# A change to a kernel

A Trainium2 kernel in raw Bass. Each change is traced through the code before it is run; then its result is given, and at the end why.

## The inputs

From the reference program:

~~~python
kernel_name = 'mk_adaln_d1_jaxref_r4_48d38d'
~~~

The reference program's inputs, by name, type and shape:

~~~text
L0_attn_x: float32 [4, 1024, 256]
L0_attn_w_qkv: float32 [768, 256]
L0_attn_b_qkv: float32 [768]
L0_attn_w_o: float32 [256, 256]
L0_attn_b_o: float32 [256]
L0_ffn_gate_weight: float32 [32, 256]
L0_ffn_e_score_correction_bias: float32 [32]
L0_ffn_experts_gate_up: float32 [32, 256, 256]
L0_ffn_experts_down: float32 [32, 256, 128]
L0_ffn_shared_gate_w: float32 [256, 256]
L0_ffn_shared_up_w: float32 [256, 256]
L0_ffn_shared_down_w: float32 [256, 256]
L0_c: float32 [4, 256]
L0_wmod: float32 [256, 1536]
~~~

## The kernel

This version passes the check below. Parts that the changes do not touch are left out, as marked.

~~~python
from contextlib import ExitStack
import concourse.bass as bass
from concourse import mybir
from concourse.alu_op_type import AluOpType as ALU
ACT = mybir.ActivationFunctionType
F32 = mybir.dt.float32
BF16 = mybir.dt.bfloat16
I32 = mybir.dt.int32
AX = mybir.AxisListType
P = 128
B, S, D = 4, 1024, 256
H, HD = 16, 16
T = B * S
KC = D // P
CH = 512
TPC = CH // P
CPB = S // CH
LN_EPS = 1e-5
# ... lines 19 to 27 stand in the diff
EPG = E // GROUPS
INTER = 128
SHARED = 256
# ... lines 31 to 34 left out
CAP = T + P
LIST_ROWS = E * CAP + E * P
TARGET = D + E
ROW = D + 2 * E
# ... lines 39 to 45 left out
    def __init__(self, eng, sem, base=0):
        self.eng, self.sem, self.count, self.links = eng, sem, base, 0
    def link(self, instruction):
        instruction.then_inc(self.sem, 1)
        self.count = self.count + 1
        self.links += 1
        self.eng.wait_ge(self.sem, self.count)
# ... lines 53 to 58 left out
        self.count = start + (end - first) * links
# ... lines 60 to 75 left out
def projection_phase(nc, env):
    NCH = B * CPB
    QKT = 2 * KC
    NARROW = 2 * D
    WIDE = 4 * D
    with ExitStack() as ctx:
        def sb(name, shape, dt):
            return ctx.enter_context(nc.sbuf_tensor(name, shape, dt))
        xin = sb("xin", [P, 2, TPC, D], F32)
# ... lines 85 to 95 left out
        parts = sb("parts", [P, QKT, 3, CH], BF16)
# ... lines 97 to 104 left out
        psT = ctx.enter_context(nc.psum_tensor("psT", [P, KC, CH], F32))
        psQK = ctx.enter_context(nc.psum_tensor("psQK", [P, QKT, CH], F32))
        psV = ctx.enter_context(nc.psum_tensor("psV", [P, 2, 2, D], F32))
# ... lines 108 to 172 left out
        def _(dve):
            LN_LINKS = 8
            def norm(c, b, u):
                chain = Chain(dve, ch, LN_LINKS * c)
                dve.wait_ge(x_in[u], 16 * (b + 1))
                for i in range(TPC):
                    ins = nc.vector.bn_stats(stats[:, u, i], xin[:, u, i])
# ... lines 180 to 215 left out
            def values(c, b, u):
                if isinstance(c, int) and c == 0:
                    dve.wait_ge(bv_in, 16)
                for n in range(2):
                    dve.wait_ge(v_done, 2 * c + n + 1)
                    if n == 0:
                        wait(dve, v_stored[u], 16 * NG * b)
                    nc.vector.tensor_tensor(
                        vst[:, u, 2 * n:2 * n + 2, :, 0:HD], psV[:, n].rearrange("p i (h d) -> p i h d", h=H),
                        env.bv_bc[:].rearrange("p (h d) -> p h d", h=H).unsqueeze(1).to_broadcast([P, 2, H, HD]),
                        ALU.add).then_inc(v_ok, 1)
# ... lines 227 to 288 left out
        def _(pe):
            def turn(c, u):
                pe.wait_ge(normed, c + 1)
                wait(pe, modulated, KC * c)
                for k in range(KC):
                    for i in range(TPC):
                        mm = nc.tensor.transpose(psT[:, k, i * P:(i + 1) * P], xhat[:, u, i, k * P:(k + 1) * P],
                                                 env.ident[:])
                    mm.then_inc(turned, 1)
            def queries_keys(c, u):
                pe.wait_ge(modulated, KC * (c + 1))
                for j in range(QKT):
# ... lines 301 to 303 left out
                    for k in range(KC):
                        mm = nc.tensor.matmul(psQK[:, j], env.wqkv[:, j // KC, k, (j % KC) * P:(j % KC) * P + P],
                                              hT[:, u, k], start=(k == 0), stop=(k == KC - 1))
                    mm.then_inc(qk_done, 1)
            def modulation():
                pe.wait_ge(silu, 1)
                pe.wait_ge(wmod_c_in, 16)
                for n in range(2):
                    for m in range(KC):
                        for k in range(KC):
                            at = (n * KC + m) * B
                            last = nc.tensor.matmul(psQK[:, 0, at:at + B],
# ... lines 316 to 319 left out
                for n in range(2):
                    for k in range(KC):
                        last = nc.tensor.matmul(psV[0:B, n].rearrange("b i d -> b (i d)"), scT[:, k],
# ... lines 323 to 325 left out
            def values(c, u):
                if isinstance(c, int) and c == 0:
                    pe.wait_ge(rows_ok, 1)
                for n in range(2):
                    wait(pe, v_ok, 2 * (c - 1) + n + 1)
                    for i in range(2):
                        for k in range(KC):
                            mm = nc.tensor.matmul(psV[:, n, i], hT[:, u, k, (2 * n + i) * P:(2 * n + i + 1) * P],
                                                  env.wqkv[:, 2, k, :], start=(k == 0), stop=(k == KC - 1))
                    mm.then_inc(v_done, 1)
# ... lines 336 to 346 left out
def attention_phase(nc, env):
    QH = S // 512
    STEPS = QH * KT
# ... lines 350 to 362 stand in the diff
        den = sb("den", [HG * HD, S // HD], F32)
        inverse = sb("inverse", [HG * HD, S // HD], F32)
        spare_to = sb("spare_to", [P, E, E], I32)
        piece_max = sb("piece_max", [P, HG * KT, 2], F32)
        row_max = sb("row_max", [P, HG * KT], F32)
        neg_max = sb("neg_max", [P, HG * KT], BF16)
        neg_max_t = sb("neg_max_t", [P, HG * KT], BF16)
        psE = ctx.enter_context(nc.psum_tensor("psE", [P, 2, 2, 512], F32))
        psM = ctx.enter_context(nc.psum_tensor("psM", [P, RING, 512], F32))
        psO = ctx.enter_context(nc.psum_tensor("psO", [P, 512], F32))
        (ones_ok, scored, exp_ok, summed, piece_done, piece_read, max_ready, max_stored, max_there, o_read,
         o_stored, den_in, inverted, inv_stored, ch) = (
            env.sem("att_" + n) for n in ("ones_ok", "scored", "exp_ok", "summed", "piece_done", "piece_read",
                                          "max_ready", "max_stored", "max_there", "o_read", "o_stored", "den_in", "inverted", "inv_stored",
                                          "chain"))
        loaded = [env.sem(f"att_loaded{g}") for g in range(NG)]
        pads_built, spare_in, const_in = (env.sem("att_" + n) for n in ("pads_built", "spare_in", "const_in"))
        def over_batches(eng, body):
            body(0, False)
# ... lines 382 to 399 stand in the diff
                sp.wait_ge(max_ready, group + 1)
# ... lines 401 to 408 stand in the diff
                    at = 2 * HD * j
                    sp.dma_start(env.o_d[bass.ds(b, 1), g * HG + j].rearrange("o r d a -> (o d) r a"),
                                 o_sb[at:at + HD]).then_inc(o_stored, 16)
                    sp.dma_start(env.den_d[bass.ds(b, 1), g, j], o_sb[at + HD:at + HD + 1]).then_inc(o_stored, 16)
            def load_sums(b, g):
                sp.wait_ge(o_stored, 16 * 2 * HG * (b * NG + g + 1))
                sp.dma_start(den[:], env.den_d[bass.ds(b, 1), g].rearrange("o j r a -> (o j r) a")).then_inc(den_in, 16)
# ... lines 416 to 419 left out
            def body(b, last):
                for g in range(NG):
                    first = isinstance(b, int) and b == 0 and g == 0
                    before = (b, g - 1) if g else (b - 1, NG - 1)
                    if not first:
                        load_sums(*before)
                        store_inverse(*before)
                    if not (last and g == NG - 1):
                        put_max(b * NG + g + 1, (g + 1) % NG)
                    if not last:
# ... lines 430 to 435 stand in the diff
            for to, of in ((env.wo, env.woT), (env.gate_w, env.gateT), (env.wsg, env.wsgT), (env.wsd, env.wsdT)):
                sp.dma_start(to[:], of.rearrange("(k p) n -> p k n", p=P)).then_inc(const_in, 16)
            sp.dma_start(env.bo_bc[:], env.bo_d.to_broadcast([P, D])).then_inc(const_in, 16)
            sp.dma_start(env.ebias[:], env.ebias_d.to_broadcast([P, E])).then_inc(const_in, 16)
# ... lines 440 to 451 left out
        def _(pool):
# ... lines 453 to 455 left out
            nc.gpsimd.iota(spare_to[:], [[P, E], [0, E]], base=T * TOPK + E * P, channel_multiplier=1
                           ).then_inc(pads_built, 1)
        @block.vector
        def _(dve):
# ... lines 460 to 466 stand in the diff
                dve.wait_ge(piece_read, PIECES * (group + 1))
                chain.link(nc.vector.tensor_tensor(row_max[:], piece_max[:, :, 0], piece_max[:, :, 1], ALU.max))
                chain.link(nc.vector.tensor_scalar(neg_max[:], row_max[:], -1.0, None, ALU.mult))
                wait(dve, max_stored, 4 * 16 * group)
                nc.vector.transpose(neg_max_t[:], neg_max[:]).then_inc(max_ready, 1)
            def invert(group):
                dve.wait_ge(den_in, 16 * (group + 1))
                wait(dve, inv_stored, 16 * group)
                nc.vector.reciprocal(inverse[:], den[:]).then_inc(inverted, 1)
            def body(b, last):
                for g in range(NG):
                    group = b * NG + g
                    more = not (last and g == NG - 1)
                    for n in range(PIECES):
                        if more:
                            piece_maximum(group + 1, n)
                        if n == PIECES * 3 // 4 and not (isinstance(group, int) and group == 0):
                            invert(group - 1)
# ... lines 485 to 491 stand in the diff
            over_batches(dve, body)
            invert(NGR - 1)
        @block.scalar
        def _(act):
            def copy_out(b, g, qh):
                act.wait_ge(summed, STEPS * (b * NG + g) + KT * (qh + 1))
                if qh == 0:
                    wait(act, o_stored, 16 * 2 * HG * (b * NG + g))
# ... lines 500 to 517 left out
            copy_out(B - 1, NG - 1, 1)
        @block.tensor
        def _(pe):
# ... lines 521 to 537 stand in the diff
                pe.wait_ge(exp_ok, 2 * (STEPS * group + s) + 2)
# ... lines 539 to 551 stand in the diff
                        share = (s + AHEAD) % STEPS
                        pieces = [] if last and to >= NG else list(pieces_of(share))
                        if pieces and share == 0:
                            pe.wait_ge(loaded[to % NG], 16 * LOADS * (b + 1 + to // NG))
# ... lines 556 to 559 left out
                        for n in pieces[1:2]:
                            piece(b * NG + to, to % NG, n)
                        if s:
                            weighted_values(group, g, s - 1)
                        elif not (isinstance(b, int) and b == 0 and g == 0):
# ... lines 565 to 571 stand in the diff
            pe.wait_ge(loaded[1], 16 * LOADS)
            for share in range(AHEAD):
                for n in pieces_of(share):
# ... lines 575 to 577 left out
def scatter_chunk(nc, env, u):
    for i in range(TPC):
        for j in range(TOPK):
            nc.gpsimd.indirect_dma_start(
                env.lists[:, :], bass.IndirectOffsetOnAxis(ap=env.slot6[:, u, i, j:j + 1], axis=0),
                env.rows[:, u, i, :], None).then_inc(env.scattered[u], 16)
# ... lines 584 to 589 stand in the diff
        def ps(name, shape, dt=F32):
            return ctx.enter_context(nc.psum_tensor(name, shape, dt))
# ... lines 592 to 597 stand in the diff
        stats = sb("stats2", [P, TPC, 6])
        mean, diff, var, std, rstd, newton, wsum, wrec, tok6 = (sb(n, [P, TPC]) for n in (
# ... lines 600 to 614 stand in the diff
        past = sb("past", [P, 2, WORD, E])
        past_n = sb("past_n", [P, 2, E])
        tile_no, tile_e, tile_w = (sb(n, [P, 2, WORD]) for n in ("tile_no", "tile_e", "tile_w"))
# ... lines 618 to 621 left out
        psX = ps("psX", [P, TPC, D])
        psT = ps("psT2", [P, KC, CH])
        psGP = ps("psGP", [P, 3 * TPC * E])
        psGU = ps("psGU", [P, 3, CH])
# ... lines 626 to 636 stand in the diff
        x_d = env.x.rearrange("(c i p) d -> c p i d", i=TPC, p=P)
        LOADS = 2 * KC + 1
# ... lines 639 to 644 left out
        def none_before(c):
            return isinstance(c, int) and c == 0
        @block.sync
        def _(sp):
# ... lines 649 to 659 left out
            def body(b, last):
                for u in range(CPB):
                    c = b * CPB + u
                    load(c, b, u)
                    part = bass.ds(c * (E // NCH), E // NCH)
# ... lines 665 to 670 left out
        @block.gpsimd
        def _(pool):
# ... lines 673 to 681 stand in the diff
                g.memset(shift_w[:, k:k + 1], float(1 << (EBITS * k))).then_inc(consts, 1)
# ... lines 683 to 703 stand in the diff
            a = nc.scalar
            def front(c, b, u):
# ... lines 706 to 729 left out
                    copy_rows(c, b, u)
            over_batches(act, body)
# ... lines 732 to 738 stand in the diff
                return ap.to_broadcast([P, *shape])
            def scale_out(b):
                wait(dve, projected, CPB * b)
                ga = env.modb[:, bass.ds(b, 1), 0, :]
                v.tensor_tensor(wo_g[:], wo[:], bc(ga, KC, D), ALU.mult)
                v.tensor_tensor(bo_g[:].unsqueeze(1), bo_bc[:].unsqueeze(1), ga, ALU.mult).then_inc(wo_ok, 1)
                dve.wait_ge(wo_ok, b + 1)
            def scale_shared(b):
                v.tensor_tensor(wsd_g[:], wsd[:], bc(env.modb[:, bass.ds(b, 1), 3, :], KC, D),
                                ALU.mult).then_inc(wsd_ok, 1)
# ... lines 749 to 756 stand in the diff
                v.tensor_copy(mean[:, 0:1], bo_bc[:, 0:1])
                for i in range(TPC):
                    ins_ = v.bn_stats(stats[:, i], tile(i))
                link(ins_)
# ... lines 761 to 763 left out
                for i in range(TPC):
                    ins_ = v.tensor_scalar(xhat[:, i], tile(i), mean[:, i:i + 1], rstd[:, i:i + 1], ALU.subtract,
                                           ALU.mult)
                link(ins_)
                link(v.tensor_tensor(xhat[:], xhat[:], bc(env.modb[:, bass.ds(b, 1), 2, :], TPC, D), ALU.mult))
                wait(dve, turned, KC * (c - 1))
                wait(dve, rows_ok, c - 1)
# ... lines 771 to 804 stand in the diff
                link(v.tensor_tensor(chosen[:], sc[:, u], sel[:], ALU.mult))
                link(v.tensor_reduce(wsum[:], chosen[:], AX.X, ALU.add))
                link(v.tensor_scalar(wsum[:], wsum[:], 1e-20, None, ALU.add))
                link(v.reciprocal(wrec[:], wsum[:]))
                wait(dve, scattered[u], 16 * TPC * TOPK * b)
                v.scalar_tensor_tensor(out=rows[:, u, :, D:TARGET], in0=chosen[:], scalar=ROUTED_SCALE,
                                       in1=bc(wrec[:].unsqueeze(2), TPC, E), op0=ALU.mult, op1=ALU.mult)
# ... lines 812 to 827 stand in the diff
                    dve.wait_ge(silu_ok, SC * c + m + 1)
                    dve.wait_ge(gu_done, 2 * (SC * c + m) + 2)
                    if m == 0:
                        wait(dve, y_done, c)
                    v.tensor_tensor(act_s[:, m], psGU[:, BANK["u", m]], silu[:, m], ALU.mult).then_inc(a_ok, 1)
            def add_shared(c):
# ... lines 834 to 842 stand in the diff
                    c = b * CPB + u
                    if u == 0:
                        scale_out(b)
                    front(c, b, u)
                    if not none_before(c):
                        add_shared(c - 1)
                        route(c - 1, b - 1 + u, (u + 1) % 2)
# ... lines 850 to 863 stand in the diff
            link(v.tensor_tensor(past[:], bc(need_cum[:].unsqueeze(1).unsqueeze(1), 2, WORD, E),
                                 bc(tile_no[:].unsqueeze(3), 2, WORD, E), ALU.is_le))
            v.tensor_reduce(tile_e[:], past[:], AX.X, ALU.add)
            link(v.tensor_tensor(past_n[:], past[:, :, WORD - 1], bc(need_f[:].unsqueeze(1), 2, E), ALU.mult))
# ... lines 868 to 874 left out
            with nc.allow_low_precision(reason="whole numbers below 2 ** 20"):
                v.tensor_reduce(table[:, :, 1], tile_w[:], AX.X, ALU.add).then_inc(table_ok, 1)
        @block.tensor
        def _(pe):
            t_ = nc.tensor
# ... lines 880 to 890 stand in the diff
                wait(pe, h2T_ok, KC * c)
                for k in range(KC):
                    for i in range(TPC):
                        mm = t_.transpose(psT[:, k, i * P:(i + 1) * P], h2[:, u, i, k * P:(k + 1) * P], env.ident[:])
                    mm.then_inc(turned, 1)
            def gate(c, u):
                pe.wait_ge(h2T_ok, KC * (c + 1))
                wait(pe, sc_ok, c)
                for i in range(TPC):
                    for k in range(KC):
                        mm = t_.matmul(logits[:, i * E:(i + 1) * E], h2T[:, u, k, i * P:(i + 1) * P], gate_w[:, k],
                                       start=(k == 0), stop=(k == KC - 1))
                mm.then_inc(gated, 1)
            def shared_in(c, u):
                for m in range(SC):
                    for n, what in enumerate(("g", "u")):
# ... lines 907 to 910 left out
                        for k in range(KC):
                            mm = t_.matmul(psGU[:, BANK[what, m]],
# ... lines 913 to 915 left out
            def shared_out(c, b):
# ... lines 917 to 922 left out
                for i in range(TPC):
                    for m in range(SC):
                        mm = t_.matmul(psX[:, i], act_s[:, m, i * P:(i + 1) * P], wsd_g[:, m], start=(m == 0),
                                       stop=(m == SC - 1))
                mm.then_inc(y_done, 1)
            def place(c):
# ... lines 929 to 936 stand in the diff
                    project(c, b, u)
                    if not none_before(c):
# ... lines 939 to 947 left out
def expert_phase(nc, env, block):
    DEEP = 8
    STEPS = TILES + 3
    with ExitStack() as ctx:
        def sb(name, shape, dt=F32):
            return ctx.enter_context(nc.sbuf_tensor(name, shape, dt))
# ... lines 954 to 956 left out
        rows = sb("ex_rows", [P, DEEP, ROW])
# ... lines 958 to 960 left out
        pair = sb("ex_pair", [P, DEEP, 2], I32)
        mark = env.lists_mark
        psX, psGU, psA, psY = (ctx.enter_context(nc.psum_tensor(n, [P, 2, 512], F32)) for n in (
# ... lines 964 to 969 left out
        env.landed = scattered
# ... lines 971 to 981 left out
        def exists(t):
            return not isinstance(t, int) or 0 <= t < TILES
        def experts(eng):
            words = {}
            def expert(t, u, back):
                k, n = divmod(u - back + WORD - 1, WORD)
                if isinstance(t, int):
                    key = (t - u) // DEEP, k
                else:
                    key = "round", k
                if key not in words:
                    words[key] = eng.value_load(place[0:1, bass.ds(t - u + WORD * k, 1), 1], min_val=0,
                                                max_val=(1 << EBITS * WORD) - 1)
                return (words[key] >> (EBITS * n)) & (E - 1)
            return expert
        @block.sync
        def _(sp):
# ... lines 999 to 1005 left out
            def body(t, u):
                if exists(t):
                    row = sp.value_load(place[0:1, bass.ds(t, 1), 0], min_val=0, max_val=LIST_ROWS - P)
                    wait(sp, x_done, t - DEEP + 1)
                    wait(sp, dest_ok, t - DEEP + 1)
                    sp.dma_start(rows[:, u], env.lists[bass.ds(row, P)]).then_inc(rows_in[u], 16)
            over_steps(sp, body)
        @block.tensor
# ... lines 1014 to 1019 stand in the diff
                    for k in range(KC):
                        mm = nc.tensor.transpose(psX[:, u % 2, k * P:(k + 1) * P], rows[:, u, k * P:(k + 1) * P],
                                                 env.ident[:])
                    mm.then_inc(x_done, 1)
                if exists(t - 1):
# ... lines 1025 to 1027 left out
                    wait(pe, act_ok, t - 2)
                    for k in range(KC):
                        mm = nc.tensor.matmul(psGU[:, n, 0:2 * INTER], xT[:, n, k * P:(k + 1) * P],
# ... lines 1031 to 1036 stand in the diff
                    nc.tensor.transpose(psA[:, u % 2, 0:P], act_e[:, u % 2], env.ident[:]).then_inc(a_done, 1)
                if exists(t - 3):
                    n = (u + 1) % 2
                    e = expert(t, u, 3)
                    pe.wait_ge(a_ok, t - 2)
# ... lines 1042 to 1068 left out
        def _(dve):
            expert = experts(dve)
# ... lines 1071 to 1113 left out
def combine_phase(nc, env, block):
    WIDE = 2
    NCH = T // P // WIDE
    BUFS = 4
    with ExitStack() as ctx:
        def sb(name, shape, dt=F32):
            return ctx.enter_context(nc.sbuf_tensor(name, shape, dt))
        six = sb("six", [P, BUFS, WIDE, TOPK, D])
        result = sb("result", [P, BUFS, WIDE, D])
        added, ch = (env.sem("co_" + n) for n in ("added", "chain"))
# ... lines 1124 to 1143 left out
        def _(dve):
            chain = Chain(dve, ch)
# ... lines 1146 to 1158 left out
def declare(nc, env, ctx):
    def sb(name, shape, dt):
        return ctx.enter_context(nc.sbuf_tensor(name, shape, dt))
    def dram(name, shape, dt):
        return nc.dram_tensor(name, shape, dt).ap()
    env.sem = lambda name: ctx.enter_context(nc.semaphore(name))
    env.ident = sb("ident", [P, P], F32)
    env.modc = sb("modc", [P, 2, KC, B], F32)
    env.modb = sb("modb", [P, B, 4, D], F32)
    env.mod_d = dram("modulation", (B, 4 * D), F32)
    env.qk_parts = dram("qk_parts", (2, 3, B, KC, P, S), BF16)
    env.v_d = dram("v_values", (B, NG, P, KT, HG * 2 * HD), F32)
    env.max_d = dram("maxima", (HG * KT, P // 32, 32), BF16)
    env.o_d = dram("o_sums", (B, H, HD, HD, S // HD), F32)
    env.inv_d = dram("inverse_sums", (B, H, HD, HD, S // HD), F32)
    env.den_d = dram("sums", (B, NG, HG, HD, S // HD), F32)
    env.lists = dram("lists", (LIST_ROWS, ROW), F32)
    env.table_d = dram("tile_table", (2 * P, 2), I32)
    env.results = dram("results", (RES_ROWS, D), F32)
def declare_projection(nc, env, ctx):
    env.wqkv = ctx.enter_context(nc.sbuf_tensor("wqkv", [P, 3, KC, D], F32))
    env.bqk = ctx.enter_context(nc.sbuf_tensor("bqk", [P, 2, KC], F32))
    env.bv_bc = ctx.enter_context(nc.sbuf_tensor("bv_bc", [P, D], F32))
def declare_routing(nc, env, ctx):
    for_sb = {"wo": [P, KC, D], "wsd": [P, KC, D], "bo_bc": [P, D], "gate_w": [P, KC, E], "ebias": [P, E],
              "wsg": [P, KC, 2 * SHARED], "pad_row": [P, ROW]}
    env.wo, env.wsd, env.bo_bc, env.gate_w, env.ebias, env.wsg, env.pad_row = (
        ctx.enter_context(nc.sbuf_tensor(name, shape, F32)) for name, shape in for_sb.items())
def declare_experts(nc, env, ctx):
    env.x2 = ctx.enter_context(nc.sbuf_tensor("x2", [P, T // P, D], F32))
    env.rows = ctx.enter_context(nc.sbuf_tensor("rows", [P, 2, TPC, ROW], F32))
    env.slot6 = ctx.enter_context(nc.sbuf_tensor("slot6", [P, 2, TPC, TOPK], I32))
    env.pad_slot = ctx.enter_context(nc.sbuf_tensor("pad_slot", [P, E], I32))
    env.scattered = [env.sem(f"scattered{u}") for u in range(CPB)]
    env.gu_w = ctx.enter_context(nc.sbuf_tensor("gu_w", [P, E, KC, 2 * INTER], F32))
    env.lists_mark = ctx.enter_context(nc.sbuf_tensor("lists_mark", [P, 2], F32))
    env.gu_in, env.pads_known, env.table_out = (env.sem(n) for n in ("gu_in", "pads_known", "table_out"))
# ... lines 1196 to 1237 left out
    env = Env()
    env.x, env.cT, env.wmod, env.wqkvT = aps["x"], aps["cT"], aps["wmod"], aps["wqkvT"]
    env.bqk_d, env.bv_d, env.woT, env.bo_d = aps["bqk_d"], aps["bv_d"], aps["woT"], aps["bo_d"]
    env.gateT, env.ebias_d, env.wsgT, env.wsdT = aps["gateT"], aps["ebias_d"], aps["wsgT"], aps["wsdT"]
    env.guT, env.downT = aps["guT"], aps["downT"]
    env.out = nc.dram_tensor("out_0_dram", (T, D), F32, kind="ExternalOutput").ap()
# ... lines 1244 to 1247 left out
~~~

## The check

Each version is built for the chip and then run in the instruction-level simulator with its race detector on. The run must end, and the outputs must be finite and agree with the reference within bounds. A version can fail by a data race, a semaphore race, a deadlock, NaN or inf, wrong values, a read of memory that it has not written, or a refusal by the build. The simulator fills memory that was never written with NaN and refuses most reads of bytes that still belong to an earlier tile.

## Change 1, to the kernel above

~~~diff
--- before.py
+++ after.py
@@ -19,9 +19,11 @@
 HG = 4
 NG = H // HG
 KT = S // P
-QROWS = 6 * HD
-Q_PART = (0, 0, 0, 1, 1, 2)
-K_PART = (0, 1, 2, 0, 1, 0)
+HALF = P // 2
+TERMS = 3
+QROWS = TERMS * HD
+Q_PART = ((0, 0, 1), (0, 1, 2))
+K_PART = ((0, 1, 0), (2, 1, 0))
 HI, MID, LO = range(3)
 E, TOPK = 32, 6
 GROUPS, TOPG = 8, 4
@@ -350,13 +352,14 @@
     PIECES = HG * (S // P) * 2
     RING = 3
     AHEAD = 3
-    LOADS = 13
+    LOADS = 2 * 2 * 2 * TERMS + 1
+    PAIRS = HG // 2
     NGR = B * NG
     with ExitStack() as ctx:
         def sb(name, shape, dt):
             return ctx.enter_context(nc.sbuf_tensor(name, shape, dt))
-        qa = [sb(f"q_rows{g}", [QROWS + 1, HG, S], BF16) for g in range(NG)]
-        ka = [sb(f"k_rows{g}", [QROWS + 1, HG, S], BF16) for g in range(NG)]
+        qa, qb, ka, kb = ([sb(f"{n}{g}", [P, PAIRS, S], BF16) for g in range(NG)]
+                          for n in ("q_main", "q_rest", "k_main", "k_rest"))
         va = [sb(f"v_cols{g}", [P, KT, HG * 2 * HD], F32) for g in range(NG)]
         probs = sb("probs", [P, 2, HG, 512], F32)
         o_sb = sb("o_sb", [P, HD, S // HD], F32)
@@ -382,18 +385,27 @@
             with eng.Fori(1, B - 1) as b:
                 body(b, False)
             body(B - 1, True)
+        def piece_at(n):
+            n, x = divmod(n, 2)
+            n, kh = divmod(n, 2)
+            h, qt = divmod(n, KT)
+            return x, h, qt, kh
         def pieces_of(n):
             return range(PIECES * n // STEPS, PIECES * (n + 1) // STEPS)
         block = ctx.enter_context(nc.Block())
         @block.sync
         def _(sp):
             def load(b, g):
-                for r in range(6):
-                    for n, (rows, part) in enumerate(((qa, Q_PART[r]), (ka, K_PART[r]))):
-                        sp.dma_start(
-                            rows[g][HD * r:HD * (r + 1)],
-                            env.qk_parts[n, part, bass.ds(b, 1), g // 2, (g % 2) * HG * HD:(g % 2 + 1) * HG * HD, :]
-                            .rearrange("o (h d) t -> (o d) h t", d=HD)).then_inc(loaded[g], 16)
+                for r in range(TERMS):
+                    for n, (rows, parts) in enumerate((((qa, qb), Q_PART), ((ka, kb), K_PART))):
+                        for x in range(2):
+                            for to, part in zip(rows, parts):
+                                at = HALF * x + HD * r
+                                of = ((g % 2) * HG + x * PAIRS) * HD
+                                sp.dma_start(
+                                    to[g][at:at + HD],
+                                    env.qk_parts[n, part[r], bass.ds(b, 1), g // 2, of:of + PAIRS * HD, :]
+                                    .rearrange("o (h d) t -> (o d) h t", d=HD)).then_inc(loaded[g], 16)
                 sp.dma_start(va[g][:], env.v_d[bass.ds(b, 1), g].rearrange("o p k n -> (o p) k n")
                              ).then_inc(loaded[g], 16)
             def put_max(group, g):
@@ -401,8 +413,11 @@
                 for n in range(P // 32):
                     sp.dma_start(env.max_d[:, n], neg_max_t[32 * n:32 * n + 32, :]).then_inc(max_stored, 16)
                 sp.wait_ge(max_stored, 4 * 16 * (group + 1))
-                sp.dma_start(qa[g][QROWS:QROWS + 1].rearrange("o h t -> o (h t)"),
-                             env.max_d.rearrange("h n r -> (h n r)").unsqueeze(0)).then_inc(max_there, 16)
+                for x in range(2):
+                    at = HALF * x + QROWS
+                    sp.dma_start(qa[g][at:at + 1].rearrange("o h t -> o (h t)"),
+                                 env.max_d[x * PAIRS * KT:(x + 1) * PAIRS * KT].rearrange("h n r -> (h n r)").unsqueeze(0)
+                                 ).then_inc(max_there, 16)
             def store(b, g):
                 sp.wait_ge(o_read, QH * (b * NG + g + 1))
                 for j in range(HG):
@@ -430,6 +445,7 @@
                         sp.wait_ge(summed, STEPS * (b * NG + g + 1))
                         load(b + 1, g)
                     store(b, g)
+            sp.wait_ge(ones_ok, 2 * NG)
             for g in range(NG):
                 load(0, g)
             put_max(0, 0)
@@ -460,7 +476,8 @@
             LINKS = 2
             def piece_maximum(group, n):
                 dve.wait_ge(piece_done, PIECES * group + n + 1)
-                nc.vector.tensor_reduce(piece_max[:].rearrange("p m k -> p (m k)")[:, n:n + 1], psM[:, n % RING], AX.X,
+                x, h, qt, kh = piece_at(n)
+                nc.vector.tensor_reduce(piece_max[:, (x * PAIRS + h) * KT + qt, kh:kh + 1], psM[:, n % RING], AX.X,
                                         ALU.max).then_inc(piece_read, 1)
             def finish(group):
                 chain = Chain(dve, ch, LINKS * group)
@@ -485,7 +502,9 @@
                     if more:
                         finish(group + 1)
             for g in range(NG):
-                nc.vector.memset(ka[g][QROWS:QROWS + 1], 1.0).then_inc(ones_ok, 1)
+                for x in range(2):
+                    at = HALF * x + HALF // 2
+                    nc.vector.memset(ka[g][at:at + HALF // 2], 1.0).then_inc(ones_ok, 1)
             for n in range(PIECES):
                 piece_maximum(0, n)
             finish(0)
@@ -521,17 +540,20 @@
             def piece(group, g, n):
                 used = n - RING if n >= RING else (-1, -3, -2)[n]
                 wait(pe, piece_read, PIECES * group + used + 1)
-                qt, h, kh = (n // 2) % KT, n // (2 * KT), n % 2
-                nc.tensor.matmul(psM[:, n % RING], qa[g][0:QROWS, h, qt * P:(qt + 1) * P],
-                                 ka[g][0:QROWS, h, kh * 512:(kh + 1) * 512], start=True, stop=True
+                x, h, qt, kh = piece_at(n)
+                rows = slice(HALF * x, HALF * x + QROWS)
+                nc.tensor.matmul(psM[:, n % RING], qa[g][rows, h, qt * P:(qt + 1) * P],
+                                 ka[g][rows, h, kh * 512:(kh + 1) * 512], start=True, stop=True
                                  ).then_inc(piece_done, 1)
             def scores(step, g, s, pair):
                 wait(pe, exp_ok, 2 * (step - 1) + pair + 1)
                 qh, kt = s // KT, s % KT
-                for i in range(2):
-                    h = 2 * pair + i
-                    mm = nc.tensor.matmul(psE[:, pair, i], ka[g][:, h, kt * P:(kt + 1) * P],
-                                          qa[g][:, h, qh * 512:(qh + 1) * 512], start=True, stop=True)
+                for q, k, rows in ((qa, ka, QROWS + 1), (qb, kb, QROWS)):
+                    for x in (0, 1) if pair == 0 else (1, 0):
+                        part = slice(HALF * x, HALF * x + rows)
+                        mm = nc.tensor.matmul(psE[:, pair, x], k[g][part, pair, kt * P:(kt + 1) * P],
+                                              q[g][part, pair, qh * 512:(qh + 1) * 512], start=(q is qa),
+                                              stop=(q is qb))
                 mm.then_inc(scored, 1)
             def weighted_values(group, g, s):
                 qh, kt = s // KT, s % KT
@@ -539,13 +561,14 @@
                 if kt == 0:
                     wait(pe, o_read, QH * group + qh)
                 for h in range(HG):
+                    x, pair = divmod(h, PAIRS)
                     mm = nc.tensor.matmul(psO[32 * h:32 * h + 32], va[g][:, kt, 32 * h:32 * h + 32],
-                                          probs[:, s % 2, h], start=(kt == 0), stop=(kt == KT - 1))
+                                          probs[:, s % 2, 2 * pair + x], start=(kt == 0), stop=(kt == KT - 1))
                 mm.then_inc(summed, 1)
             def body(b, last):
                 for g in range(NG):
                     group = b * NG + g
-                    pe.wait_ge(max_there, 16 * (group + 1))
+                    pe.wait_ge(max_there, 2 * 16 * (group + 1))
                     for s in range(STEPS):
                         step = STEPS * group + s
                         to = g + 1 + (s + AHEAD) // STEPS
@@ -565,7 +588,6 @@
                             weighted_values(group - 1, (g - 1) % NG, STEPS - 1)
                         for n in pieces[2:]:
                             piece(b * NG + to, to % NG, n)
-            pe.wait_ge(ones_ok, NG)
             pe.wait_ge(loaded[0], 16 * LOADS)
             for n in range(PIECES):
                 piece(0, 0, n)
@@ -584,6 +606,9 @@
 def route_phase(nc, env, block):
     NCH = B * CPB
     SC = SHARED // P
+    KEYS = 8
+    LOWEST = -3.0e38
+    STRUCK = -3.2e38
     with ExitStack() as ctx:
         def sb(name, shape, dt=F32):
             return ctx.enter_context(nc.sbuf_tensor(name, shape, dt))
@@ -592,6 +617,7 @@
         wo, wsd, bo_bc, gate_w, ebias, wsg = env.wo, env.wsd, env.bo_bc, env.gate_w, env.ebias, env.wsg
         wo_g, wsd_g = (sb(n, [P, KC, D]) for n in ("wo_g", "wsd_g"))
         bo_g = sb("bo_g", [P, D])
+        ones_row = sb("ones_row", [1, P])
         vals, inv, h2T = (sb(n, [P, 2, KC, CH]) for n in ("vals", "inv", "h2T"))
         xin, h2 = (sb(n, [P, 2, TPC, D]) for n in ("xin2", "h2"))
         xhat = sb("xhat2", [P, TPC, D])
@@ -600,15 +626,14 @@
             "mean2", "diff2", "var2", "std2", "rstd2", "newton2", "wsum", "wrec", "tok6"))
         rows, slot6, pad_slot, pad_row = env.rows, env.slot6, env.pad_slot, env.pad_row
         sc = sb("sc", [P, 2, TPC, E])
-        sfc, masked, slot, chosen, rank = (sb(n, [P, TPC, E]) for n in ("sfc", "masked", "slot", "chosen", "rank"))
-        gmax, gmask, top, top_f = (sb(n, [P, TPC, 8]) for n in ("gmax", "gmask", "top", "top_f"))
-        top_at = sb("top_at", [P, TPC, 8], mybir.dt.uint32)
-        gmatch = sb("gmatch", [P, TPC, GROUPS, TOPG])
-        hot, picked = (sb(n, [P, TPC, TOPK, E]) for n in ("hot", "picked"))
+        sfc, slot, chosen, rank = (sb(n, [P, TPC, E]) for n in ("sfc", "slot", "chosen", "rank"))
+        masked, unmasked = (sb(n, [P, TPC, E + KEYS - TOPK]) for n in ("masked", "unmasked"))
+        gmax, gleft = (sb(n, [P, TPC, GROUPS + KEYS - TOPG]) for n in ("gmax", "gleft"))
+        gmask, top, gkeys, keys = (sb(n, [P, TPC, KEYS]) for n in ("gmask", "top", "gkeys", "keys"))
         sel = sb("sel", [P, TPC, E], BF16)
-        count = sb("count", [P, TPC + 1, E])
-        iota_e, list_at, pad_at, need_f, need_cum, ones_e = (sb(n, [P, E]) for n in (
-            "iota_e", "list_at", "pad_at", "need_f", "need_cum", "ones_e"))
+        following, list_at, total, need_f, need_cum, ones_e = (sb(n, [P, E]) for n in (
+            "following", "list_at", "total", "need_f", "need_cum", "ones_e"))
+        pad_at = sb("pad_at", [P, 1])
         need_i = sb("need_i", [P, E], I32)
         before, ones = (sb(n, [P, P], BF16) for n in ("before", "ones"))
         mark = sb("mark", [P, 1])
@@ -626,11 +651,11 @@
         BANK = {("g", 0): 0, ("u", 0): 1, ("g", 1): 2, ("u", 1): 0}
         logits, psP = psGP[:, 0:TPC * E], psGP[:, TPC * E:]
         (varied, std_ok, vals_ok, projected, x2_ok, h2_ok, rows_ok, turned, h2T_ok, gated, sc_ok, sel_ok,
-         placed, routed, gu_done, silu_ok, a_ok, y_done, y_read, wo_ok, wsd_ok, consts, ch,
+         placed, placed_read, routed, gu_done, silu_ok, a_ok, y_done, y_read, wo_ok, wsd_ok, row_ok, consts, ch,
          table_ok, zeroed, marked) = (env.sem("rt_" + n) for n in (
             "varied", "std_ok", "vals_ok", "projected", "x2_ok", "h2_ok", "rows_ok", "turned", "h2T_ok",
-            "gated", "sc_ok", "sel_ok", "placed", "routed", "gu_done", "silu_ok", "a_ok", "y_done",
-            "y_read", "wo_ok", "wsd_ok", "consts", "chain",
+            "gated", "sc_ok", "sel_ok", "placed", "placed_read", "routed", "gu_done", "silu_ok", "a_ok", "y_done",
+            "y_read", "wo_ok", "wsd_ok", "row_ok", "consts", "chain",
             "table_ok", "zeroed", "marked"))
         ins = [env.sem(f"rt_in{u}") for u in range(CPB)]
         scattered = env.scattered
@@ -673,9 +698,9 @@
             g = nc.gpsimd
             floats = {"allow_small_or_imprecise_dtypes": True}
             g.memset(ones[:], 1.0).then_inc(consts, 1)
-            g.iota(iota_e[:], [[1, E]], base=0, channel_multiplier=0, **floats).then_inc(consts, 1)
-            g.iota(list_at[:], [[CAP, E]], base=0, channel_multiplier=0, **floats).then_inc(consts, 1)
-            g.iota(pad_at[:], [[CAP, E]], base=0, channel_multiplier=1, **floats).then_inc(consts, 1)
+            g.iota(following[:], [[CAP, E]], base=1, channel_multiplier=0, **floats).then_inc(consts, 1)
+            g.iota(list_at[:], [[CAP, E]], base=1, channel_multiplier=0, **floats).then_inc(consts, 1)
+            g.iota(pad_at[:], [[0, 1]], base=-1, channel_multiplier=1, **floats).then_inc(consts, 1)
             g.iota(tok6[:], [[TOPK * P - TOPK, TPC]], base=-1, channel_multiplier=TOPK, **floats).then_inc(consts, 1)
             g.iota(tile_no[:], [[P, 2], [1, WORD]], base=1 - WORD, channel_multiplier=1, **floats).then_inc(consts, 1)
             for k in range(WORD):
@@ -683,21 +708,14 @@
             pool.wait_ge(consts, CONSTS - 1)
             g.affine_select(out=before[:], in_=ones[:], compare_op=ALU.is_gt, fill=0.0, base=0, pattern=[[1, P]],
                             channel_multiplier=-1).then_inc(consts, 1)
-            def values(c, b, u):
-                pool.wait_ge(ins[u], 16 * LOADS * (b + 1))
-                g.tensor_tensor(vals[:, u], vals[:, u], inv[:, u], ALU.mult).then_inc(vals_ok, 1)
             def body(b, last):
                 for u in range(CPB):
                     c = b * CPB + u
-                    if not last:
-                        values(c + 2, b + 1, u)
                     pool.wait_ge(rows_ok, c + 1)
                     pool.wait_ge(routed, c + 1)
                     wait(pool, marked, c)
                     g.tensor_tensor(mark[:], pad_row[:, 0:1], pad_row[:, 0:1], ALU.add).then_inc(marked, 1)
                     scatter_chunk(nc, env, u)
-            for u in range(CPB):
-                values(u, 0, u)
             over_batches(pool, body)
         @block.scalar
         def _(act):
@@ -732,7 +750,7 @@
         @block.vector
         def _(dve):
             v = nc.vector
-            LINKS = 72
+            LINKS = 56
             chain = Chain(dve, ch)
             link = chain.link
             def bc(ap, *shape):
@@ -749,8 +767,6 @@
             def front(c, b, u):
                 def tile(i):
                     return env.x2[:, bass.ds(TPC * c + i, 1)].rearrange("p o d -> p (o d)")
-                dve.wait_ge(ins[u], 16 * LOADS * (b + 1))
-                link(v.tensor_tensor(xin[:, u], xin[:, u], bc(bo_g[:].unsqueeze(1), TPC, D), ALU.add))
                 dve.wait_ge(projected, c + 1)
                 v.tensor_tensor(env.x2[:, bass.ds(TPC * c, TPC)], psX[:], xin[:, u], ALU.add).then_inc(x2_ok, 1)
                 dve.wait_ge(x2_ok, c + 1)
@@ -771,34 +787,33 @@
                 v.tensor_tensor(h2[:, u], xhat[:], bc(env.modb[:, bass.ds(b, 1), 1, :], TPC, D),
                                 ALU.add).then_inc(h2_ok, 1)
                 dve.wait_ge(h2_ok, c + 1)
-            def best(of):
-                v.tensor_copy(top_f[:, :, 0:1], of[:, :, 0:1])
+            def values(c, b, u):
+                dve.wait_ge(ins[u], 16 * LOADS * (b + 1))
+                v.tensor_tensor(vals[:, u], vals[:, u], inv[:, u], ALU.mult).then_inc(vals_ok, 1)
+            def largest(of, width, count, keys):
+                v.tensor_copy(top[:, :, 0:1], of[:, :, 0:1])
                 for i in range(TPC):
-                    ins_ = v.max(top[:, i], of[:, i])
+                    ins_ = v.max(top[:, i], of[:, i, 0:width])
                 link(ins_)
-                v.tensor_copy(top_f[:, :, 0:1], of[:, :, 0:1])
+                link(v.tensor_copy(keys[:, :, 0:count], top[:, :, 0:count]))
+            def strike(of, keys, left):
+                v.tensor_copy(left[:, :, 0:1], of[:, :, 0:1])
                 for i in range(TPC):
-                    ins_ = v.max_index(top_at[:, i], top[:, i], of[:, i])
+                    ins_ = v.match_replace(left[:, i], keys[:, i], of[:, i], STRUCK)
                 link(ins_)
-                link(v.tensor_copy(top_f[:], top_at[:]))
             def route(c, b, u):
                 dve.wait_ge(sc_ok, c + 1)
                 link(v.tensor_tensor(sfc[:], sc[:, u], bc(ebias[:].unsqueeze(1), TPC, E), ALU.add))
-                link(v.tensor_reduce(gmax[:], sfc[:].rearrange("p i (g k) -> p i g k", g=GROUPS), AX.X, ALU.max))
-                best(gmax)
-                link(v.tensor_tensor(gmatch[:], bc(iota_e[:, 0:GROUPS].unsqueeze(1).unsqueeze(3), TPC, GROUPS, TOPG),
-                                     bc(top_f[:, :, 0:TOPG].unsqueeze(2), TPC, GROUPS, TOPG), ALU.is_equal))
-                link(v.tensor_reduce(gmask[:], gmatch[:], AX.X, ALU.max))
-                for i in range(TPC):
-                    ins_ = v.tensor_tensor(masked[:, i].rearrange("p (g k) -> p g k", g=GROUPS),
-                                           sfc[:, i].rearrange("p (g k) -> p g k", g=GROUPS),
-                                           bc(gmask[:, i].unsqueeze(2), GROUPS, EPG), ALU.mult)
-                link(ins_)
-                best(masked)
-                link(v.tensor_tensor(hot[:], bc(iota_e[:].unsqueeze(1).unsqueeze(1), TPC, TOPK, E),
-                                     bc(top_f[:, :, 0:TOPK].unsqueeze(3), TPC, TOPK, E), ALU.is_equal))
-                with nc.allow_low_precision(reason="zeros and ones"):
-                    v.tensor_reduce(sel[:], hot[:].rearrange("p i j e -> p i e j"), AX.X, ALU.max).then_inc(sel_ok, 1)
+                link(v.tensor_reduce(gmax[:, :, 0:GROUPS], sfc[:].rearrange("p i (g k) -> p i g k", g=GROUPS), AX.X, ALU.max))
+                largest(gmax, GROUPS, TOPG, gkeys)
+                strike(gmax, gkeys, gleft)
+                link(v.tensor_tensor(gmask[:], gmax[:, :, 0:GROUPS], gleft[:, :, 0:GROUPS], ALU.not_equal))
+                link(v.tensor_tensor(masked[:, :, 0:E].rearrange("p i (g k) -> p i g k", g=GROUPS),
+                                     sfc[:].rearrange("p i (g k) -> p i g k", g=GROUPS),
+                                     bc(gmask[:].unsqueeze(3), TPC, GROUPS, EPG), ALU.mult))
+                largest(masked, E, TOPK, keys)
+                strike(masked, keys, unmasked)
+                v.tensor_tensor(sel[:], masked[:, :, 0:E], unmasked[:, :, 0:E], ALU.not_equal).then_inc(sel_ok, 1)
                 dve.wait_ge(sel_ok, c + 1)
                 v.tensor_tensor_scan(rank[:].rearrange("p i e -> p (i e)"), ones[:, 0:TPC * E],
                                      sel[:].rearrange("p i e -> p (i e)"), 0.0, ALU.mult, ALU.add)
@@ -812,16 +827,14 @@
                 v.tensor_tensor(rows[:, u, :, TARGET:ROW].bitcast(I32), rank[:], bc(tok6[:].unsqueeze(2), TPC, E),
                                 ALU.add)
                 dve.wait_ge(placed, c + 1)
+                link(v.tensor_tensor(slot[:], psP[:, 0:TPC * E].rearrange("p (i e) -> p i e", i=TPC),
+                                     bc(following[:].unsqueeze(1), TPC, E), ALU.add))
+                link(v.tensor_tensor(slot[:], slot[:], sel[:], ALU.mult))
+                v.tensor_tensor(following[:], psP[:, TPC * E:(TPC + 1) * E], following[:], ALU.add).then_inc(placed_read, 1)
                 for i in range(TPC):
-                    link(v.tensor_tensor(count[:, i + 1], psP[:, (TPC + i) * E:(TPC + i + 1) * E], count[:, i],
-                                         ALU.add))
-                link(v.tensor_tensor(slot[:], psP[:, 0:TPC * E].rearrange("p (i e) -> p i e", i=TPC),
-                                     count[:, 0:TPC], ALU.add))
-                link(v.tensor_tensor(slot[:], slot[:], bc(list_at[:].unsqueeze(1), TPC, E), ALU.add))
-                link(v.tensor_tensor(picked[:], hot[:], bc(slot[:].unsqueeze(2), TPC, TOPK, E), ALU.mult))
-                with nc.allow_low_precision(reason="whole numbers below 2 ** 24"):
-                    v.tensor_reduce(slot6[:, u], picked[:], AX.X, ALU.add).then_inc(routed, 1)
-                link(v.tensor_copy(count[:, 0], count[:, TPC]))
+                    ins_ = v.max(top[:, i], slot[:, i])
+                link(ins_)
+                v.tensor_scalar(slot6[:, u], top[:, :, 0:TOPK], -1.0, None, ALU.add).then_inc(routed, 1)
                 link(v.tensor_scalar(tok6[:], tok6[:], float(TOPK * CH), None, ALU.add))
             def multiply_shared(c):
                 for m in range(SC):
@@ -834,9 +847,11 @@
                 dve.wait_ge(y_done, c + 1)
                 x2 = env.x2[:, bass.ds(TPC * c, TPC)]
                 v.tensor_tensor(x2, psX[:], x2, ALU.add).then_inc(y_read, 1)
+            v.memset(ones_row[:], 1.0).then_inc(row_ok, 1)
             v.memset(ones_e[:], 1.0).then_inc(zeroed, 1)
-            v.memset(count[:, 0], 0.0).then_inc(zeroed, 1)
-            dve.wait_ge(zeroed, 2)
+            for fixed in (gmax[:, :, GROUPS:], masked[:, :, E:], gkeys[:], keys[:]):
+                v.memset(fixed, LOWEST).then_inc(zeroed, 1)
+            dve.wait_ge(zeroed, 5)
             dve.wait_ge(consts, CONSTS)
             def body(b, last):
                 for u in range(CPB):
@@ -850,14 +865,19 @@
                     if u == 0:
                         scale_shared(b)
                     multiply_shared(c)
+                    if not last:
+                        values(c + 2, b + 1, u)
+            for u in range(CPB):
+                values(u, 0, u)
             body(0, False)
             chain.loop(1, B - 1, LINKS, lambda b: body(b, False))
             body(B - 1, True)
             add_shared(NCH - 1)
             route(NCH - 1, B - 1, CPB - 1)
-            total = count[:, TPC]
-            v.tensor_tensor(pad_slot[:], total, pad_at[:], ALU.add).then_inc(env.pads_known, 1)
-            link(v.tensor_scalar(need_i[:], total, float(P - 1), None, ALU.add))
+            dve.wait_ge(placed_read, NCH)
+            v.tensor_tensor(pad_slot[:], following[:], bc(pad_at[:], E), ALU.add).then_inc(env.pads_known, 1)
+            link(v.tensor_tensor(total[:], following[:], list_at[:], ALU.subtract))
+            link(v.tensor_scalar(need_i[:], total[:], float(P - 1), None, ALU.add))
             link(v.tensor_scalar(need_i[:], need_i[:], P.bit_length() - 1, None, ALU.arith_shift_right))
             link(v.tensor_copy(need_f[:], need_i[:]))
             link(v.tensor_tensor_scan(need_cum[:], ones_e[:], need_f[:], 0.0, ALU.mult, ALU.add))
@@ -880,11 +900,13 @@
             def project(c, b, u):
                 pe.wait_ge(vals_ok, c + 1)
                 pe.wait_ge(wo_ok, b + 1)
+                if none_before(c):
+                    pe.wait_ge(row_ok, 1)
                 wait(pe, y_read, c - 1)
                 for i in range(TPC):
                     for m in range(KC):
-                        mm = t_.matmul(psX[:, i], vals[:, u, m, i * P:(i + 1) * P], wo_g[:, m], start=(m == 0),
-                                       stop=(m == KC - 1))
+                        t_.matmul(psX[:, i], vals[:, u, m, i * P:(i + 1) * P], wo_g[:, m], start=(m == 0), stop=False)
+                    mm = t_.matmul(psX[:, i], ones_row[:], bo_g[0:1, :], start=False, stop=True)
                 mm.then_inc(projected, 1)
             def turn(c, u):
                 pe.wait_ge(h2_ok, c + 1)
@@ -929,8 +951,14 @@
                 pe.wait_ge(sel_ok, c + 1)
                 wait(pe, routed, c)
                 flat = sel[:].rearrange("p i e -> p (i e)")
-                t_.matmul(psP[:, 0:TPC * E], before[:], flat, start=True, stop=True)
-                t_.matmul(psP[:, TPC * E:2 * TPC * E], ones[:], flat, start=True, stop=True).then_inc(placed, 1)
+                t_.matmul(psP[:, 0:TPC * E], before[:], flat, start=True, stop=False)
+                for i in range(TPC - 1):
+                    later = TPC - 1 - i
+                    t_.matmul(psP[:, (i + 1) * E:TPC * E].rearrange("p (i e) -> p i e", e=E), ones[:],
+                              sel[:, i:i + 1].to_broadcast([P, later, E]), start=False, stop=(later == 1))
+                for i in range(TPC):
+                    mm = t_.matmul(psP[:, TPC * E:(TPC + 1) * E], ones[:], sel[:, i], start=(i == 0), stop=(i == TPC - 1))
+                mm.then_inc(placed, 1)
             def body(b, last):
                 for u in range(CPB):
                     c = b * CPB + u
@@ -1014,6 +1042,8 @@
         def _(pe):
             expert = experts(pe)
             def body(t, u):
+                if u == 0 and exists(t - 1):
+                    expert(t, u, 1)
                 if exists(t):
                     wait_rows(pe, t, u)
                     wait(pe, x_ok, t - 1)
@@ -1031,6 +1061,8 @@
                                               gu_w[:, bass.ds(e, 1), k].rearrange("p o n -> p (o n)"),
                                               start=(k == 0), stop=(k == KC - 1))
                     mm.then_inc(gu_done, 1)
+                    if u + 1 < DEEP and exists(t):
+                        expert(t + 1, u + 1, 1)
                 if exists(t - 2):
                     pe.wait_ge(act_ok, t - 1)
                     wait(pe, a_ok, t - 3)
~~~

### Trace

1. Hunks in order.
 - Constants: `QROWS` becomes 3*16 = 48, and part tables become two sets of three.
 - Attention buffers: `qa, qb, ka, kb` of `[P, 2, S]`, `LOADS` = 25.
 - `piece_at`, `load`, `put_max` (two DMAs on `max_there`), and an SP wait `ones_ok, 2 * NG`.
 - DVE: `piece_max` index and two `memset`s per group. PE: row-halved `piece`, `scores`, `probs` index, `max_there` wait doubled, `ones_ok` wait removed.
 - Routing buffers: `ones_row`, padded `masked`/`gmax`, `following`, one-column `pad_at`; `count`, `hot`, `picked`, `iota_e` go.
 - `values` moves from Pool to DVE, `LINKS` 72 to 56, the `xin` bias add goes, and selection uses `match_replace`.
 - `slot6` comes from `v.max`; `placed_read` is new.
 - PE: bias row matmul in `project`, prefix sums in `place`, early `expert` calls in the expert phase.

2. Product terms. Pairs are (0,0),(0,1),(1,0) in the main tiles and (0,2),(1,1),(2,0) in the rest: the same six as before. DMAs per group: 3*2*2*2 + 1 = 25 = `LOADS`. For x=1, r=2 the rows are 96..111. The source offset `(g % 2) * 64 + x * 32` picks heads 2x and 2x+1 of the group. Shapes are `[16, 2, 1024]` both sides.

3. Are the ones ordered against the loads? `memset(ka[g][at:at + HALF // 2], 1.0)` covers 32..63 and 96..127; loads overwrite 32..47 and 96..111. That overlap is a WAW, closed by `sp.wait_ge(ones_ok, 2 * NG)` = 8 before any load, and 4*2 memsets increment it. They stand first on DVE, before `piece_maximum(0, n)`, so there is no cycle. PE's removed wait follows through `loaded`. Rows 48 and 112 keep 1.0 on reloads.

4. Unwritten rows? `scores` reads 0..48 and 64..112 of the main tiles, 0..47 and 64..111 of the rest. Row 48/112 of `qa` comes from `put_max`. Rows 49..63 of `qa` are unwritten but unread. Closed.

5. Maximum layout. Piece n=0: x=0,h=0,qt=0,kh=0; n=30: n//2=15 gives x=0, kh=1, n=7: h=0, qt=7; n=63: x=1, kh=1, h=1, qt=7. Column `(x * 2 + h) * 8 + qt` reaches 31, and all 64 cells are filled once. `put_max` for x sends columns 16x..16x+15, as (h, qt, n, r), which is token order. The maximum is over three terms only, but it is only a softmax shift, already rounded to bf16, so the quotient is unchanged.

6. `max_there`: 32 per group. Can group+1's increments meet group's wait? `put_max(group+1)` waits on `max_ready`, whose last pieces PE issues inside group's body, after `pe.wait_ge(max_there, 2 * 16 * (group + 1))`. No. The same chain covers the reuse of `max_d`.

7. Row tiles against banks. The Trainium skill's PSUM page says different row tiles may not write one bank together. In `scores`, bank (pair, x) is written only by half x: order x0, x1, x0, x1 for pair 0, with `start` on `qa` and accumulation on `qb`. In `piece`, n and n+3 share a bank with different halves, but the `piece_read` wait stands between. The last matmul carries `scored`; the TensorE page states matmuls complete in program order. `probs` slot 2*pair+x matches `psE[:, pair, x]`, and `weighted_values` uses h = 2x+pair. Closed.

8. `values` on DVE. It waits `ins[u]` for 5 loads, `xin` included, and values(c) always precedes front(c) on DVE: (0),(1) before body(0), then c+2 at the end of c. That replaces the removed wait in `front`. Does DVE block? Load(c+2) needs buffers freed by `projected`, `x2_ok`, `vals_ok` of c, all past by then; the SP wait lines (649 to 659, 665 to 670) are left out. No printed line makes a cycle.

9. Bias matmul. `ones_row` is guarded by `row_ok`, `bo_g` by `wo_ok` (incremented on its write). Overwriting `bo_g` waits `projected` at CPB*b. K=1, fp32 both sides, N=256. Two tiles i share a bank of `psX`, but i's group ends before i+1's `start` clears bits. Its array rows overlap the full-height matmuls before it, so these are not disjoint row tiles.

10. `LINKS`, per u. Front loses 1. Selection: old 1+1+3+1+1+1+3+1 = 12, new 1+1+2+1+1+1+2+1 = 10. Tail: old 4+1+1+1+1+1 = 9, new 4. So 36 - 8 = 28, and 2*28 = 56. Exact.

11. Selection. `gkeys` holds 4 maxima and 4 `LOWEST`; `gmax` has exactly 4 `LOWEST` columns. `keys` holds 6 and 2, with 2 padded columns. Thus pads absorb pad keys, one replacement each; equal keys strike successive occurrences. `zeroed`: 1+4 = 5. -3.2e38 is finite in fp32. `sel` is bf16 0/1 from `not_equal`, no reduction.

12. Does `tensor_copy(top[:, :, 0:1], ...)` followed at once by `v.max(top[:, i], ...)` race? It is a write after write on one in-order DVE queue. The VectorE page warns of same-engine read-after-write, and the next op does not start until the pipe drains; here no read lies between, and `link(ins_)` precedes the reader. The same holds for `left`. The order is the queue's, though no semaphore shows it; some doubt stays.

13. `place`. First matmul clears and writes 0:128; then i=0 adds to 32:128, i=1 to 64:128, i=2 to 96:128: exclusive prefix. Column block 128:160 starts after that group is finished, so the bit clear harms nothing. Columns 0:96 get no matmul with `stop`, which the PSUM page says has no effect on hardware. One bank holds `psGP` (1536 bytes).

14. Slots. `following` starts at CAP*e+1; slot*sel leaves six positive values; top six minus one gives rows below 2^24 exactly. Their order in j changes, but each scatter sends the same row and the destination lies in the row. `following` is read by `slot` first, then updated; its next read comes after many links. PE's next `place` waits `routed`, later than `placed_read`. `slot6` reuse is guarded by `scattered[u]`. At the end: pad_slot = CAP*e + count + p, and total = following - list_at. `consts` still gets the same number of increments.

15. Whether `gate` may meet DVE reads of the shared bank depends on lines left out (939 to 947); the shared bank is unchanged.

16. Expert calls: `expert(t + 1, u + 1, 1)` loads the same key and address the next step would, within the round; t=0 makes no load before `wait_rows`. Closed.

17. Weighing: no fault was followed to a failure. The riskiest new access is the DVE read of `xin` without its own wait, closed by `dve.wait_ge(ins[u], 16 * LOADS * (b + 1))` in `values`. Residual risk: the unsynchronised rewrite of `top`, and unseen SP waits. Forecast: the version should pass.

Verdict before the run: it passes the check (chance of passing: 79 in 100).

### Result

The version failed with a data race.

~~~text
RaceCondition: Single-core race (core 0)
WRITE(top) without proper synchronization with prior op WRITE(top) which is DVE instruction #1411, but this WRITE is only synchronized with DVE instructions through #1410.
Prior Instruction I-12540 : DVE TensorCopy wait:S[rt_chain]>=22 out=[dt.float32@top_set:[[32, 128], [8, 4]]] in=[dt.float32@gmax_set:[[48, 128], [12, 4]]] 
Current Instruction I-12541 : DVE Max out=[dt.float32@top_set:[[32, 128], [1, 8]]] in=[dt.float32@gmax_set:[[48, 128], [1, 8]]] 
~~~

## Trying a fix

The message pairs I-12540, DVE instruction #1411, the TensorCopy in `largest` that writes the first column of each 8-wide row of `top`, with I-12541, the Max that writes row 0 of `top`. The Max is synchronized only through #1410, because only the copy waits on `rt_chain`. Step 12 raised this pair, but queue order gives no completion. The change moved the copy's target from the separate `top_f` to `top`. `strike` has the same slip on `left`. The copied values are never used, so each copy needs a target that the following loop neither reads nor writes. In `largest` that is `keys`, rewritten only after `link(ins_)`; in `strike` it is `top`, already read out by a linked copy. Both avoid a new tile and keep the link count.

~~~diff
--- before.py
+++ after.py
@@ -792,5 +792,5 @@
                 v.tensor_tensor(vals[:, u], vals[:, u], inv[:, u], ALU.mult).then_inc(vals_ok, 1)
             def largest(of, width, count, keys):
-                v.tensor_copy(top[:, :, 0:1], of[:, :, 0:1])
+                v.tensor_copy(keys[:, :, 0:1], of[:, :, 0:1])
                 for i in range(TPC):
                     ins_ = v.max(top[:, i], of[:, i, 0:width])
@@ -798,5 +798,5 @@
                 link(v.tensor_copy(keys[:, :, 0:count], top[:, :, 0:count]))
             def strike(of, keys, left):
-                v.tensor_copy(left[:, :, 0:1], of[:, :, 0:1])
+                v.tensor_copy(top[:, :, 0:1], of[:, :, 0:1])
                 for i in range(TPC):
                     ins_ = v.match_replace(left[:, i], keys[:, i], of[:, i], STRUCK)
~~~

The Max and match_replace loops no longer touch what the copy before them writes, and `link(ins_)` orders each copy before the next use of its target. Earlier readers of `keys` and `top` are behind links too. No link or byte is added, so 56 stands. What remains are later faults hidden by this one: the pad keys, and the left-out SP waits. None was followed to a failure, so a pass is likely. Chance of passing: 83 in 100.

The patched version passed the check.

The run confirms that moving the two filler targets clears the race and that no second fault stood behind it for the check; the patched version was not run on a chip. It cures the fault by removing the overlap and gives up no part of the change. The `strike` line was never reported or tested alone, so its part in the pass is not proven.

## Why change 1 failed

The deciding rule, from the message, is that issue order on the Vector queue does not order two overlapping writes for this check; a wait or an explicit drain has to. Before the change no such order was needed: the filler copy wrote `top_f` while `v.max` wrote `top`.

Whether a chip would be harmed is unclear. The Trainium skill's VectorE page denies that DRAIN is a visibility fence and measures stale same-engine reads; the pair here is a write after a write, and it was not run on a chip. A late copy would leave the first element in place of the maximum.

The trace in hindsight. Step 12 found the exact pair and closed it wrongly: "It is a write after write on one in-order DVE queue", and "the next op does not start until the pipe drains". The VectorE page adds that this gap is not a data-visibility fence and that a next op that is not held starts earlier. That no read lies between the two writes does not order them, and `link(ins_)` protects only what comes after the maxima.

The removed line `v.tensor_copy(top_f[:, :, 0:1], of[:, :, 0:1])` showed the difference before the run. The step's extension to `left` repeats the error; the failing run stopped before that pair.

The recount in step 10 holds: 28 per u and 56 per trip, and the patched version passed with that count. Step 17 ranked the `xin` read as riskiest, above this overlap, although it kept step 12's doubt as a residual risk.

To carry over. When an unlinked filler instruction is pointed at a new buffer, check every instruction that no wait separates from it, not only the next one, for a read or write of the bytes it writes. On the Vector queue this check wants a wait or an explicit drain even between two overlapping writes.
